# A change to a kernel

A Trainium2 kernel in Tile for eight cores. Each change is traced through the code before it is run; then its result is given, and at the end why.

## The inputs

From the reference program:

~~~python
kernel_name = 'mk_metaformer_d1_conv_nchw512_r4_e4b340'
~~~

The reference program's inputs, by name, type and shape, before any split over the cores:

~~~text
x: bfloat16 [16, 128, 32, 32]
L0_conv_Wq: bfloat16 [8, 128, 16]
L0_conv_Wk: bfloat16 [8, 128, 16]
L0_conv_Wv: bfloat16 [8, 128, 16]
L0_conv_Wproj: bfloat16 [128, 128]
L0_conv_bproj: bfloat16 [128]
L0_ffn_w_gating: bfloat16 [128, 16]
L0_ffn_w1: bfloat16 [16, 128, 512]
L0_ffn_w2: bfloat16 [16, 512, 128]
~~~

## The kernel

This version passes the check below. Lines that stand in the diff are not repeated here, as marked.

~~~python
import numpy as np
import concourse.bass as bass
from concourse import mybir
F32 = mybir.dt.float32
BF = mybir.dt.bfloat16
U32 = mybir.dt.uint32
ALU = mybir.AluOpType
ACTF = mybir.ActivationFunctionType
AX = mybir.AxisListType
def input_shard_spec():
    return {"x": (("core_a", "core_b", "hbm"), None, None, None)}
def _consts():
    import ml_dtypes
    k = np.arange(128)
    ident = np.eye(128)
    upper = (k[:, None] < k[None, :]).astype(np.float32)
    ones = np.ones((128, 128))
    sel = (k[:, None] == 32 * (k[None, :] // 32) + 16).astype(np.float32)
    iota = np.tile(np.arange(256)[None, :], (128, 1))
    cb = np.concatenate([ident, upper, ones, sel, iota], axis=1).astype(ml_dtypes.bfloat16)
    ebase = np.tile(256.0 * np.arange(16)[None, :], (128, 1))
    kb = (k % 32 == 16).astype(np.float32)[:, None]
    mhalf = np.full((128, 8), -0.5)
    cf = np.concatenate([ebase, kb, mhalf], axis=1).astype(np.float32)
    return cb, cf
def kernel(tc, ins, outs):
    nc = tc.nc
    out = outs[0]
    x = ins["x"]
    cbn, cfn = _consts()
    cb_d = nc.inline_tensor(cbn, name="cbn")
    cf_d = nc.inline_tensor(cfn, name="cfn")
    from contextlib import ExitStack
    with ExitStack() as es:
        cp = es.enter_context(tc.sbuf_pool(name="const", bufs=1))
        bp = es.enter_context(tc.sbuf_pool(name="batch", bufs=2))
        pp = es.enter_context(tc.sbuf_pool(name="pexp", bufs=6))
        wp = es.enter_context(tc.sbuf_pool(name="work", bufs=2))
        dp = es.enter_context(tc.tile_pool(name="dram", bufs=1, space=bass.MemoryType.DRAM))
        psS = es.enter_context(tc.psum_pool(name="psS", bufs=3))
        psO = es.enter_context(tc.psum_pool(name="psO", bufs=1))
        psM = es.enter_context(tc.psum_pool(name="psM", bufs=1))
        X = [bp.tile([128, 1024], BF, name="X") for _ in range(2)]
        cb = cp.tile([128, 768], BF, name="cb")
        cf = cp.tile([128, 25], F32, name="cf")
        wst = cp.tile([128, 3, 8, 16], BF, name="wst")
        wqk = cp.tile([128, 2, 8, 32], BF, name="wqk")
        wpr = cp.tile([128, 2, 128], BF, name="wpr")
        wgb = cp.tile([128, 16], BF, name="wgb")
# ... lines 50 to 56 stand in the diff
            nc.sync.dma_start(out=X[0][:, hh * 512:(hh + 1) * 512], in_=x[0].rearrange("c h w -> c (h w)")[:, hh * 512:(hh + 1) * 512])
        nc.scalar.dma_start(out=cb[:], in_=cb_d[:])
        for i, n in enumerate(("L0_conv_Wq", "L0_conv_Wk", "L0_conv_Wv")):
            (nc.scalar, nc.sync, nc.sync)[i].dma_start(out=wst[:, i], in_=ins[n].rearrange("h c d -> c h d"))
        nc.scalar.dma_start(out=cf[:], in_=cf_d[:])
        nc.sync.dma_start(out=X[1][:], in_=x[1].rearrange("c h w -> c (h w)"))
        nc.sync.dma_start(out=wgb[:], in_=ins["L0_ffn_w_gating"][:, :])
        for hg in range(2):
            for h in range(4):
                r = (hg * 4 + h) * 16
                nc.sync.dma_start(out=wpr[32 * h:32 * h + 16, hg, :], in_=ins["L0_conv_Wproj"][r:r + 16, :])
        nc.sync.dma_start(out=wpr[16:17, 0, :], in_=ins["L0_conv_bproj"][None, :])
        ident, upper, ones, sel, iota = (cb[:, 0:128], cb[:, 128:256], cb[:, 256:384], cb[:, 384:512], cb[:, 512:768])
        ebase, kb, mhalf = cf[:, 0:16], cf[:, 16:17], cf[:, 17:25]
        nc.gpsimd.tensor_copy(wqk[:, :, :, 0:16], wst[:, 0:2])
        nc.gpsimd.tensor_copy(wgf[:], wgb[:])
        nc.scalar.preload_act_table_set("natural_log_exp_and_others")
        def late_loads(after):
            for hh in range(2):
                d = nc.sync.dma_start(out=w1[:, hh * 8:hh * 8 + 8], in_=ins["L0_ffn_w1"][hh * 8:hh * 8 + 8].rearrange("e d h -> d e h"))
                tc.add_manual_dep(d.ins, after.ins.name, mybir.DependencyInfo(mybir.DependencyClass.Sync, mybir.DependencyReason.DATA), reason="late")
            for hh in range(2):
                d = nc.sync.dma_start(out=w2[:, hh * 8:hh * 8 + 8], in_=ins["L0_ffn_w2"][hh * 8:hh * 8 + 8].rearrange("e (p t) d -> p e t d", t=4))
                tc.add_manual_dep(d.ins, after.ins.name, mybir.DependencyInfo(mybir.DependencyClass.Sync, mybir.DependencyReason.DATA), reason="late")
        vaug = []
        for b in range(2):
            va = bp.tile([128, 8, 8, 32], BF, name="vaug")
# ... lines 84 to 107 stand in the diff
            else:
# ... lines 109 to 161 stand in the diff
                x1c[b] = bp.tile([128, 1024], F32, name="x1c")
                tn[b] = bp.tile([128, 8, 128], BF, name="tn")
                lg[b] = bp.tile([128, 8, 16], F32, name="lg")
                mv2[b] = bp.tile([128, 8, 2], F32, name="mv2")
# ... lines 166 to 272 stand in the diff
                xi_d = xi_ds[b]
                scs = []
                for k in range(2):
# ... lines 276 to 297 stand in the diff
                        for i in range(2):
                            e = ep * 2 + i
                            v.tensor_scalar(out=C[:, j, i, :], in0=iota, scalar1=pc[:, j, e:e + 1], scalar2=gs[:, j, e:e + 1], op0=ALU.is_equal, op1=ALU.mult)
                    ps = mtile([128, 512], F32)
# ... lines 302 to 356 stand in the diff
        zbig = pp.tile([128, 16, 128], BF, name="zbig", bufs=1)
        nc.gpsimd.memset(zbig[:], 0.0)
        xi_ds, eo_ds = {}, {}
        for b in range(2):
            eo_ds[b] = dp.tile([4224, 128], BF, name="eo%d" % b)
            nc.sync.dma_start(out=eo_ds[b][4096:4224, :], in_=zbig[:, 0, :])
        xi_ds[0] = dp.tile([4096, 128], BF, name="xi0")
# ... lines 364 to 372 stand in the diff
        O = {}
        def emit_S(g):
            ps = psS.tile([128, 2, 512], F32, name="s")
            for i, (b, t, hg, s, h) in enumerate(groups[g]):
                nc.tensor.matmul(ps[:, i, :], lhsT=kT[b][32 * h:32 * h + 32, hg, s * 128:(s + 1) * 128], rhs=qT[b][32 * h:32 * h + 32, hg, t * 512:(t + 1) * 512], start=True, stop=True)
            n = len(groups[g])
            p = pp.tile([128, 2, 512], BF, name="P")
            a = nc.scalar.activation(out=p[:, 0:n, :], in_=ps[:, 0:n, :], func=ACTF.Exp)
            if g == 4:
                late_loads(a)
            P[g] = p
        def emit_AV(g):
            p = P.pop(g)
            for i, (b, t, hg, s, h) in enumerate(groups[g]):
                if s == 0 and h == 0:
                    O[b, t, hg] = psO.tile([128, 512], F32, name="o")
                o = O[b, t, hg]
                nc.tensor.matmul(o[32 * h:32 * h + 32, :], lhsT=vaug[b][:, s, hg * 4 + h, :], rhs=p[:, i, :], start=(s == 0), stop=(s == 7))
# ... lines 391 to 411 stand in the diff
            emit_S(0)
            emit_S(1)
            emit_S(2)
            for g in range(0, ng, 2):
                if g > 0:
                    emit_S(g + 2) if g + 2 < ng else None
                if g + 3 < ng:
                    emit_S(g + 3)
# ... lines 420 to 434 stand in the diff
~~~

## The check

Each version is built for the chip and then run in the instruction-level simulator with its race detector on. The run must end, and the outputs must be finite and agree with the reference within bounds. A version can fail by a data race, a semaphore race, a deadlock, NaN or inf, wrong values, a read of memory that it has not written, or a refusal by the build. The simulator fills memory that was never written with NaN and refuses most reads of bytes that still belong to an earlier tile. Tile gives a tile its slot at its first write; tiles of one tag take their slots in the order in which the code first writes them, while other ready work may be reordered; a deadlock over slots is found when the kernel is built. The race detector takes semaphore waits and drains, with what follows from them, as order. Queue order serves between TensorE's matmuls and transposes, except in the row-tile case below; on another engine it does not order a compute instruction's write after an earlier compute instruction's read, whatever the distance. It also counts as data races, when nothing orders them, two engines on one PSUM bank and 32-partition quadrant, reads included; two matmuls from different row tiles of one tiling mode into one bank and quadrant; and two Pool instructions in which different Q7 cores both read or both write the same 16 partitions, the cores being counted from each operand's start partition. A wait on an engine's compute instruction covers its earlier compute instructions. Most reads of SBUF or PSUM bytes last written under another tensor's name are refused, padding included.

## Change 1, to the kernel above

~~~diff
--- before.py
+++ after.py
@@ -50,7 +50,7 @@
         w1 = cp.tile([128, 16, 512], BF, name="w1")
         w2 = cp.tile([128, 16, 4, 128], BF, name="w2")
         wgf = cp.tile([128, 16], F32, name="wgf")
-        wsum = cp.tile([128, 16], F32, name="wsum")
+        wgc = cp.tile([128, 16], F32, name="wgc")
         nc.gpsimd.memset(wqk[:], 0.0)
         nc.gpsimd.memset(wpr[:], 0.0)
         for hh in range(2):
@@ -84,24 +84,30 @@
             (nc.vector if b == 0 else nc.gpsimd).memset(va[:, :, :, 16:32], 1.0)
             vaug.append(va)
         wide = [True]
+        half = [0]
+        mfix = psM.tile([128, 512], F32, name="m")
         def mtile(shape, dt):
+            n = 1
+            for v in shape[1:]:
+                n *= v
             if wide[0]:
-                n = 1
-                for v in shape[1:]:
-                    n *= v
                 t = psS.tile([128, 2048 if dt == BF else 1024], dt, name="s")
-                ap = t[:, 0:n]
-                if len(shape) == 3:
-                    ap = ap.rearrange("p (a b) -> p a b", a=shape[1])
-                elif len(shape) == 4:
-                    ap = ap.rearrange("p (a b c) -> p a b c", a=shape[1], b=shape[2])
-                return ap
-            return psM.tile(shape, dt, name="m")[:]
+            else:
+                half[0] ^= 1
+                t = mfix[:, half[0] * 256:half[0] * 256 + 256]
+                if dt == BF:
+                    t = t.bitcast(BF)
+            ap = t[:, 0:n]
+            if len(shape) == 3:
+                ap = ap.rearrange("p (a b) -> p a b", a=shape[1])
+            elif len(shape) == 4:
+                ap = ap.rearrange("p (a b c) -> p a b c", a=shape[1], b=shape[2])
+            return ap
         qT, kT, XT = [None, None], [None, None], [None, None]
         def rstd_of(mv, n, eps, name, use_act):
-            ve = wp.tile([128, n], F32, name=name + "v")
-            nc.vector.tensor_scalar(out=ve[:], in0=mv[:, :, 1], scalar1=eps, scalar2=None, op0=ALU.add)
-            rs = wp.tile([128, n], F32, name=name + "r")
+            ve = wp.tile([128, n], F32, name=name + "_ve")
+            nc.vector.tensor_scalar(out=ve[:], in0=mv, scalar1=eps, scalar2=None, op0=ALU.add)
+            rs = wp.tile([128, n], F32, name=name + "_rs")
             if use_act:
                 nc.scalar.activation(out=rs[:], in_=ve[:], func=ACTF.Ln)
                 nc.scalar.activation(out=rs[:], in_=rs[:], func=ACTF.Exp, scale=-0.5)
@@ -109,53 +115,65 @@
                 nc.gpsimd.tensor_tensor(out=rs[:], in0=ve[:], in1=mhalf[:, 0:n], op=ALU.pow)
             return rs
         def prologue(b):
-            tp = mtile([128, 1024], BF)
-            for j in range(8):
-                nc.tensor.transpose(tp[:, j * 128:(j + 1) * 128], X[b][:, j * 128:(j + 1) * 128], ident)
-                if j == 3:
-                    yield 1
             XT[b] = bp.tile([128, 8, 128], BF, name="XT")
-            nc.vector.tensor_copy(XT[b][:].rearrange("p j c -> p (j c)"), tp[:])
-            yield
+            qT[b] = bp.tile([128, 2, 1024], BF, name="qT")
+            kT[b] = bp.tile([128, 2, 1024], BF, name="kT")
+            w = wide[0]
+            nj = 8 if w else 4
+            for j0 in range(0, 8, nj):
+                tp = mtile([128, nj * 128], BF)
+                for j in range(nj):
+                    nc.tensor.transpose(tp[:, j * 128:(j + 1) * 128], X[b][:, (j0 + j) * 128:(j0 + j + 1) * 128], ident)
+                nc.vector.tensor_copy(XT[b][:, j0:j0 + nj].rearrange("p j c -> p (j c)"), tp)
+                yield 0.45, 0
             st = wp.tile([128, 8, 6], F32, name="st")
             mv = wp.tile([128, 8, 2], F32, name="mv")
             for j in range(8):
                 nc.vector.bn_stats(out=st[:, j, :], in_=XT[b][:, j, :])
                 nc.vector.bn_aggr(out=mv[:, j, :], in_=st[:, j, :])
-            rs = rstd_of(mv, 8, 1e-6, "p", b == 0)
+                yield 0.35, 0
+            rs = rstd_of(mv[:, :, 1], 8, 1e-6, "p", b == 0)
+            yield 0.1, 0 if w else 3
             xs = bp.tile([128, 8, 128], BF, name="xs")
             for j in range(8):
                 nc.vector.tensor_scalar(out=xs[:, j, :], in0=XT[b][:, j, :], scalar1=mv[:, j, 0:1], scalar2=rs[:, j:j + 1], op0=ALU.subtract, op1=ALU.mult)
+                yield 0.15, 2 if j == 7 else 0
             xsf = xs[:].rearrange("p j c -> p (j c)")
-            qT[b] = bp.tile([128, 2, 1024], BF, name="qT")
-            kT[b] = bp.tile([128, 2, 1024], BF, name="kT")
+            cw = 1024 if w else 256
             for hg in range(2):
                 for which in range(2):
-                    for c in range(2):
-                        ps = mtile([128, 512], F32)
-                        nc.tensor.matmul(ps[:], lhsT=wqk[:, which, hg * 4:hg * 4 + 4, :].rearrange("p h d -> p (h d)"), rhs=xsf[:, c * 512:(c + 1) * 512], start=True, stop=True)
+                    for c in range(0, 1024, cw):
+                        ps = mtile([128, cw], F32)
+                        for c2 in range(0, cw, 512):
+                            n = min(512, cw)
+                            nc.tensor.matmul(ps[:, c2:c2 + n], lhsT=wqk[:, which, hg * 4:hg * 4 + 4, :].rearrange("p h d -> p (h d)"), rhs=xsf[:, c + c2:c + c2 + n], start=True, stop=True)
                         if which == 0:
-                            nc.vector.tensor_scalar(out=qT[b][:, hg, c * 512:(c + 1) * 512], in0=ps[:], scalar1=0.25, scalar2=None, op0=ALU.mult)
+                            nc.vector.tensor_scalar(out=qT[b][:, hg, c:c + cw], in0=ps, scalar1=0.25, scalar2=None, op0=ALU.mult)
+                        elif w:
+                            nc.scalar.activation(out=kT[b][:, hg, c:c + cw], in_=ps, func=ACTF.Identity, bias=kb)
                         else:
-                            nc.vector.tensor_scalar(out=kT[b][:, hg, c * 512:(c + 1) * 512], in0=ps[:], scalar1=kb, scalar2=None, op0=ALU.add)
-                        yield
-            for jj in range(2):
-                ps = mtile([128, 4, 8, 16], F32)
-                for j in range(4):
-                    nc.tensor.matmul(ps[:, j].rearrange("p h d -> p (h d)"), lhsT=xs[:, jj * 4 + j, :], rhs=wst[:, 2].rearrange("p h d -> p (h d)"), start=True, stop=True)
-                nc.vector.tensor_copy(vaug[b][:, jj * 4:jj * 4 + 4, :, 0:16], ps[:])
-                yield
+                            nc.vector.tensor_scalar(out=kT[b][:, hg, c:c + cw], in0=ps, scalar1=kb, scalar2=None, op0=ALU.add)
+                        yield 0.4, 0
+            nv = 4 if w else 2
+            for jj in range(0, 8, nv):
+                ps = mtile([128, nv, 128], F32)
+                for j in range(nv):
+                    nc.tensor.matmul(ps[:, j], lhsT=xs[:, jj + j, :], rhs=wst[:, 2].rearrange("p h d -> p (h d)"), start=True, stop=True)
+                nc.vector.tensor_copy(vaug[b][:, jj:jj + nv, :, 0:16], ps.rearrange("p j (h d) -> p j h d", h=8))
+                yield 0.4, 0
         On = {}
         x1T, x1c, tn, lg, mv2, rs2 = {}, {}, {}, {}, {}, {}
         def norm_o(b, tcn, hg, osb):
-            den = mtile([128, 512], F32)
-            nc.tensor.matmul(den[:], lhsT=sel, rhs=osb[:], start=True, stop=True)
             o = wp.tile([128, 512], BF, name="On%d" % hg)
-            rc = wp.tile([128, 512], F32, name="rc")
-            nc.vector.reciprocal(rc[:], den[:])
-            nc.vector.tensor_tensor(out=o[:], in0=osb[:], in1=rc[:], op=ALU.mult)
             On[b, tcn, hg] = o
-            yield
+            cw = 512 if wide[0] else 256
+            for c in range(0, 512, cw):
+                den = mtile([128, cw], F32)
+                nc.tensor.matmul(den, lhsT=sel, rhs=osb[:, c:c + cw], start=True, stop=True)
+                rc = wp.tile([128, cw], F32, name="rc")
+                nc.vector.reciprocal(rc[:], den)
+                nc.vector.tensor_tensor(out=o[:, c:c + cw], in0=osb[:, c:c + cw], in1=rc[:], op=ALU.mult)
+                yield 0.65, 0 if c + cw < 512 else 2
         def post(b, tcn):
             if tcn == 0:
                 x1T[b] = bp.tile([128, 8, 128], F32, name="x1T")
@@ -166,107 +184,115 @@
                 rs2[b] = bp.tile([128, 8], F32, name="rs2")
             o = [On[b, tcn, 0], On[b, tcn, 1]]
             j0 = tcn * 4
-            pa = mtile([128, 512], F32)
-            for hg in range(2):
-                nc.tensor.matmul(pa[:], lhsT=wpr[:, hg, :], rhs=o[hg][:], start=(hg == 0), stop=(hg == 1))
-            nc.vector.tensor_tensor(out=x1T[b][:, j0:j0 + 4, :].rearrange("p j c -> p (j c)"), in0=pa[:], in1=XT[b][:, j0:j0 + 4, :].rearrange("p j c -> p (j c)"), op=ALU.add)
-            yield
-            pb = mtile([128, 4, 128], F32)
-            for j in range(4):
+            nj = 4 if wide[0] else 2
+            for ja in range(0, 4, nj):
+                pa = mtile([128, nj * 128], F32)
                 for hg in range(2):
-                    nc.tensor.matmul(pb[:, j, :], lhsT=o[hg][:, j * 128:(j + 1) * 128], rhs=wpr[:, hg, :], start=(hg == 0), stop=(hg == 1))
-                if j == 1:
-                    yield 1
-            nc.vector.tensor_tensor(out=x1c[b][:, tcn * 512:(tcn + 1) * 512], in0=pb[:].rearrange("p j c -> p (j c)"), in1=X[b][:, tcn * 512:(tcn + 1) * 512], op=ALU.add)
-            yield
+                    nc.tensor.matmul(pa, lhsT=wpr[:, hg, :], rhs=o[hg][:, ja * 128:(ja + nj) * 128], start=(hg == 0), stop=(hg == 1))
+                nc.vector.tensor_tensor(out=x1T[b][:, j0 + ja:j0 + ja + nj, :].rearrange("p j c -> p (j c)"), in0=pa, in1=XT[b][:, j0 + ja:j0 + ja + nj, :].rearrange("p j c -> p (j c)"), op=ALU.add)
+                yield 0.45, 0
+            for ja in range(0, 4, nj):
+                pb = mtile([128, nj, 128], F32)
+                for j in range(nj):
+                    for hg in range(2):
+                        nc.tensor.matmul(pb[:, j, :], lhsT=o[hg][:, (ja + j) * 128:(ja + j + 1) * 128], rhs=wpr[:, hg, :], start=(hg == 0), stop=(hg == 1))
+                nc.vector.tensor_tensor(out=x1c[b][:, (j0 + ja) * 128:(j0 + ja + nj) * 128], in0=pb.rearrange("p j c -> p (j c)"), in1=X[b][:, (j0 + ja) * 128:(j0 + ja + nj) * 128], op=ALU.add)
+                yield 0.45, 0
             st = wp.tile([128, 4, 6], F32, name="st2")
             for j in range(4):
                 nc.vector.bn_stats(out=st[:, j, :], in_=x1T[b][:, j0 + j, :])
                 nc.vector.bn_aggr(out=mv2[b][:, j0 + j, :], in_=st[:, j, :])
-            ve = wp.tile([128, 4], F32, name="ve2")
-            nc.vector.tensor_scalar(out=ve[:], in0=mv2[b][:, j0:j0 + 4, 1], scalar1=1e-5, scalar2=None, op0=ALU.add)
-            nc.gpsimd.tensor_tensor(out=rs2[b][:, j0:j0 + 4], in0=ve[:], in1=mhalf[:, 0:4], op=ALU.pow)
-            for j in range(j0, j0 + 4):
-                nc.vector.tensor_scalar(out=tn[b][:, j, :], in0=x1T[b][:, j, :], scalar1=mv2[b][:, j, 0:1], scalar2=rs2[b][:, j:j + 1], op0=ALU.subtract, op1=ALU.mult)
+                yield 0.35, 0
+            rs = rstd_of(mv2[b][:, j0:j0 + 4, 1], 4, 1e-5, "q", wide[0])
+            nc.gpsimd.tensor_copy(rs2[b][:, j0:j0 + 4], rs[:])
             pl = mtile([128, 4, 16], F32)
             for j in range(4):
-                if j == 2:
-                    yield 1
-                nc.tensor.matmul(pl[:, j, :], lhsT=x1c[b][:, (j0 + j) * 128:(j0 + j + 1) * 128], rhs=wgf[:], start=True, stop=True)
-            nc.vector.tensor_copy(lg[b][:, j0:j0 + 4, :], pl[:])
-            yield
+                nc.tensor.matmul(pl[:, j, :], lhsT=x1c[b][:, (j0 + j) * 128:(j0 + j + 1) * 128], rhs=wgc[:], start=True, stop=True)
+            nc.vector.tensor_copy(lg[b][:, j0:j0 + 4, :], pl)
+            yield 0.7, 1
+            for j in range(j0, j0 + 4):
+                nc.vector.tensor_scalar(out=tn[b][:, j, :], in0=x1T[b][:, j, :], scalar1=mv2[b][:, j, 0:1], scalar2=rs[:, j - j0:j - j0 + 1], op0=ALU.subtract, op1=ALU.mult)
+                yield 0.2, 0
         def bc(ap, shape):
-            return ap.unsqueeze(2).to_broadcast(shape)
+            return ap.unsqueeze(len(shape) - 1).to_broadcast(shape)
         def moe(b):
             S3 = [128, 8, 16]
+            S4 = [128, 8, 2, 16]
             v = nc.vector
-            mean = mv2[b][:, :, 0]
-            t0 = wp.tile(S3, F32, name="g0")
-            v.tensor_tensor(out=t0[:], in0=wsum[:].unsqueeze(1).to_broadcast(S3), in1=bc(mean, S3), op=ALU.mult)
-            l2 = wp.tile(S3, F32, name="g1")
-            v.tensor_tensor(out=l2[:], in0=lg[b][:], in1=t0[:], op=ALU.subtract)
+            l2 = lg[b]
             m1 = wp.tile([128, 8], F32, name="m1")
             v.tensor_reduce(out=m1[:], in_=l2[:], axis=AX.X, op=ALU.max)
-            d = wp.tile(S3, F32, name="gd")
+            d = wp.tile(S3, F32, name="gd", bufs=1)
             v.tensor_tensor(out=d[:], in0=l2[:], in1=bc(m1[:], S3), op=ALU.subtract)
-            mk = wp.tile([128, 8, 2, 16], BF, name="mk")
+            mk = wp.tile(S4, BF, name="mk")
             v.tensor_scalar(out=mk[:, :, 0, :], in0=d[:], scalar1=0.0, scalar2=None, op0=ALU.is_ge)
-            d2 = wp.tile(S3, F32, name="gd2")
+            yield 0.6, 0
+            d2 = wp.tile(S3, F32, name="gd2", bufs=1)
             v.scalar_tensor_tensor(out=d2[:], in0=mk[:, :, 0, :], scalar=-1e30, in1=d[:], op0=ALU.mult, op1=ALU.add)
             m2 = wp.tile([128, 8], F32, name="m2")
             v.tensor_reduce(out=m2[:], in_=d2[:], axis=AX.X, op=ALU.max)
             v.tensor_tensor(out=mk[:, :, 1, :], in0=d2[:], in1=bc(m2[:], S3), op=ALU.is_ge)
-            dr = wp.tile(S3, F32, name="gdr")
-            v.tensor_tensor(out=dr[:], in0=d[:], in1=bc(rs2[b][:], S3), op=ALU.mult)
-            ee = wp.tile(S3, F32, name="gee")
+            yield 0.6, 0
+            dr = wp.tile(S3, F32, name="gdr", bufs=1)
+            nc.gpsimd.tensor_tensor(out=dr[:], in0=d[:], in1=bc(rs2[b][:], S3), op=ALU.mult)
+            m2r = wp.tile([128, 8], F32, name="m2r")
+            nc.gpsimd.tensor_tensor(out=m2r[:], in0=m2[:], in1=rs2[b][:], op=ALU.mult)
+            yield 0.1, 3
+            ee = wp.tile(S3, F32, name="gee", bufs=1)
             nc.scalar.activation(out=ee[:], in_=dr[:], func=ACTF.Exp)
-            m2r = wp.tile([128, 8], F32, name="m2r")
-            v.tensor_tensor(out=m2r[:], in0=m2[:], in1=rs2[b][:], op=ALU.mult)
             e2 = wp.tile([128, 8], F32, name="e2")
             nc.scalar.activation(out=e2[:], in_=m2r[:], func=ACTF.Exp)
-            z = wp.tile([128, 8], F32, name="z")
-            v.tensor_reduce(out=z[:], in_=ee[:], axis=AX.X, op=ALU.add)
-            dn = wp.tile([128, 8], F32, name="dn")
-            v.scalar_tensor_tensor(out=dn[:], in0=z[:], scalar=1e-9, in1=e2[:], op0=ALU.mult, op1=ALU.add)
-            v.tensor_scalar(out=dn[:], in0=dn[:], scalar1=1.0, scalar2=None, op0=ALU.add)
-            gg = wp.tile([128, 2, 8], F32, name="gg")
-            v.reciprocal(gg[:, 0, :], dn[:])
-            v.tensor_tensor(out=gg[:, 1, :], in0=gg[:, 0, :], in1=e2[:], op=ALU.mult)
-            pos = mtile([128, 9, 32], F32)
+            pos = mtile([128, 8, 32], F32)
             v8 = mk[:].rearrange("p j k e -> p j (k e)")
             nc.tensor.matmul(pos[:, 0:8, :], lhsT=upper, rhs=v8, start=True, stop=False, skip_group_check=True)
             for j in range(7):
                 n = 7 - j
                 nc.tensor.matmul(pos[:, j + 1:8, :], lhsT=ones, rhs=v8[:, j, :].unsqueeze(1).to_broadcast([128, n, 32]), start=False, stop=(j == 6), skip_group_check=True)
+            pv = wp.tile(S4, F32, name="pv", bufs=1)
+            v.tensor_copy(pv[:].rearrange("p j k e -> p j (k e)"), pos)
+            yield 0.6, 0
+            pt = mtile([128, 16], F32)
             for j in range(8):
-                nc.tensor.matmul(pos[:, 8, :], lhsT=ones, rhs=v8[:, j, :], start=False, stop=(j == 7), skip_group_check=True)
-            pv = wp.tile([128, 9, 2, 16], F32, name="pv")
-            v.tensor_copy(pv[:].rearrange("p j k e -> p j (k e)"), pos[:])
+                nc.tensor.matmul(pt, lhsT=ones, rhs=mk[:, j, 0, :], start=(j == 0), stop=(j == 7))
             cnt = wp.tile([128, 16], F32, name="cnt")
-            v.tensor_scalar(out=cnt[:], in0=pv[:, 8, 0, :], scalar1=256.0, scalar2=None, op0=ALU.min)
-            v.tensor_tensor(out=pv[:, 0:8, 1, :], in0=pv[:, 0:8, 1, :], in1=cnt[:].unsqueeze(1).to_broadcast(S3), op=ALU.add)
-            pm = wp.tile([128, 2, 8, 16], F32, name="pm")
-            for k in range(2):
-                v.scalar_tensor_tensor(out=pm[:, k], in0=pv[:, 0:8, k, :], scalar=1.0, in1=mk[:, :, k, :], op0=ALU.add, op1=ALU.mult)
-            pc = wp.tile(S3, F32, name="pc")
-            v.tensor_tensor(out=pc[:], in0=pm[:, 0], in1=pm[:, 1], op=ALU.add)
-            v.tensor_scalar(out=pc[:], in0=pc[:], scalar1=-1.0, scalar2=None, op0=ALU.add)
-            gt = wp.tile([128, 2, 8, 16], F32, name="gt")
-            for k in range(2):
-                v.tensor_tensor(out=gt[:, k], in0=mk[:, :, k, :], in1=bc(gg[:, k, :], S3), op=ALU.mult)
-            gs = wp.tile(S3, F32, name="gs")
-            v.tensor_tensor(out=gs[:], in0=gt[:, 0], in1=gt[:, 1], op=ALU.add)
-            ixf = wp.tile([128, 2, 8], F32, name="ixf")
-            for k in range(2):
-                q = wp.tile(S3, F32, name="ixa")
-                v.tensor_scalar(out=q[:], in0=pv[:, 0:8, k, :], scalar1=255.5, scalar2=1e6, op0=ALU.is_ge, op1=ALU.mult)
-                v.tensor_tensor(out=q[:], in0=q[:], in1=pv[:, 0:8, k, :], op=ALU.add)
-                v.tensor_tensor(out=q[:], in0=q[:], in1=ebase.unsqueeze(1).to_broadcast(S3), op=ALU.add)
-                v.tensor_tensor(out=q[:], in0=q[:], in1=mk[:, :, k, :], op=ALU.mult)
-                v.tensor_reduce(out=ixf[:, k, :], in_=q[:], axis=AX.X, op=ALU.add)
-            ix = wp.tile([128, 2, 8], U32, name="ix")
+            v.tensor_scalar(out=cnt[:], in0=pt, scalar1=256.0, scalar2=None, op0=ALU.min)
+            yield 0.4, 0
+            v.tensor_tensor(out=pv[:, :, 1, :], in0=pv[:, :, 1, :], in1=cnt[:].unsqueeze(1).to_broadcast(S3), op=ALU.add)
+            z = wp.tile([128, 8], F32, name="z")
+            v.tensor_reduce(out=z[:], in_=ee[:], axis=AX.X, op=ALU.add)
+            dn = wp.tile([128, 8], F32, name="dn")
+            v.scalar_tensor_tensor(out=dn[:], in0=z[:], scalar=1e-9, in1=e2[:], op0=ALU.mult, op1=ALU.add)
+            yield 0.6, 0
+            v.tensor_scalar(out=dn[:], in0=dn[:], scalar1=1.0, scalar2=None, op0=ALU.add)
+            gg = wp.tile([128, 2, 8], F32, name="gg")
+            v.reciprocal(gg[:, 0, :], dn[:])
+            v.tensor_tensor(out=gg[:, 1, :], in0=gg[:, 0, :], in1=e2[:], op=ALU.mult)
+            yield 0.4, 0
+            if b == 1:
+                pm = wp.tile(S4, F32, name="pm", bufs=1)
+                v.scalar_tensor_tensor(out=pm[:], in0=pv[:], scalar=1.0, in1=mk[:], op0=ALU.add, op1=ALU.mult)
+                pc = wp.tile(S3, F32, name="pc", bufs=1)
+                v.tensor_tensor(out=pc[:], in0=pm[:, :, 0], in1=pm[:, :, 1], op=ALU.add)
+                v.tensor_scalar(out=pc[:], in0=pc[:], scalar1=-1.0, scalar2=None, op0=ALU.add)
+                gt = wp.tile([128, 2, 8, 16], F32, name="gt", bufs=1)
+                for k in range(2):
+                    v.tensor_tensor(out=gt[:, k], in0=mk[:, :, k, :], in1=bc(gg[:, k, :], S3), op=ALU.mult)
+                gs = wp.tile(S3, F32, name="gs", bufs=1)
+                v.tensor_tensor(out=gs[:], in0=gt[:, 0], in1=gt[:, 1], op=ALU.add)
+                yield 1, 0
+            g = nc.gpsimd
+            q = wp.tile(S4, F32, name="ixa", bufs=1)
+            g.tensor_scalar(out=q[:], in0=pv[:], scalar1=255.5, scalar2=1e6, op0=ALU.is_ge, op1=ALU.mult)
+            g.tensor_tensor(out=q[:], in0=q[:], in1=pv[:], op=ALU.add)
+            q2 = wp.tile(S4, F32, name="ixb", bufs=1)
+            g.tensor_tensor(out=q2[:], in0=q[:], in1=ebase.unsqueeze(1).to_broadcast([128, 16, 16]).rearrange("p (j k) e -> p j k e", k=2), op=ALU.add)
+            g.tensor_tensor(out=q2[:], in0=q2[:], in1=mk[:], op=ALU.mult)
+            yield 0.1, 3
+            ixf = wp.tile([128, 8, 2], F32, name="ixf")
+            v.tensor_reduce(out=ixf[:], in_=q2[:], axis=AX.X, op=ALU.add)
+            ix = wp.tile([128, 8, 2], U32, name="ix")
             v.tensor_scalar(out=ix[:], in0=ixf[:], scalar1=4096.0, scalar2=None, op0=ALU.min)
-            yield
+            yield 0.5, 0
             eo_d = eo_ds[b]
             xg = bp.tile([128, 16, 256], BF, name="xg")
             if b == 0:
@@ -276,22 +302,28 @@
                     for j in range(8):
                         tg = wp.tile([128, 128], BF, name="tg", bufs=4)
                         v.tensor_scalar(out=tg[:], in0=tn[b][:, j, :], scalar1=gg[:, k, j:j + 1], scalar2=None, op0=ALU.mult)
-                        d = nc.gpsimd.indirect_dma_start(out=xi_d[0:4096, :], out_offset=bass.IndirectOffsetOnAxis(ap=ix[:, k, j:j + 1], axis=0), in_=tg[:], in_offset=None, bounds_check=4095, oob_is_err=False)
+                        dd = nc.gpsimd.indirect_dma_start(out=xi_d[0:4096, :], out_offset=bass.IndirectOffsetOnAxis(ap=ix[:, j, k:k + 1], axis=0), in_=tg[:], in_offset=None, bounds_check=4095, oob_is_err=False)
                         for q in scs:
-                            tc.declare_no_dep(d.ins, q.ins, reason="scatters write distinct rows")
-                        scs.append(d)
-                    yield
+                            tc.declare_no_dep(dd.ins, q.ins, reason="scatters write distinct rows")
+                        scs.append(dd)
+                        yield 0.1, 1
+                yield 0, 3
+                xrs = []
+                for ep in range(8):
+                    xr = wp.tile([128, 2, 2, 128], BF, name="xr", bufs=5)
+                    dd = nc.sync.dma_start(out=xr[:].rearrange("p e s d -> p (e s) d"), in_=xi_d[ep * 512:(ep + 1) * 512, :].rearrange("(q p) d -> p q d", p=128))
+                    for q in scs:
+                        tc.add_manual_dep(dd.ins, q.ins.name, mybir.DependencyInfo(mybir.DependencyClass.Sync, mybir.DependencyReason.DATA), reason="scattered rows")
+                    xrs.append(xr)
+                yield 0, 5
             for ep in range(8):
                 if b == 0:
-                    xr = wp.tile([128, 2, 2, 128], BF, name="xr", bufs=3)
-                    d = nc.sync.dma_start(out=xr[:].rearrange("p e s d -> p (e s) d"), in_=xi_d[ep * 512:(ep + 1) * 512, :].rearrange("(q p) d -> p q d", p=128))
-                    for q in scs:
-                        tc.add_manual_dep(d.ins, q.ins.name, mybir.DependencyInfo(mybir.DependencyClass.Sync, mybir.DependencyReason.DATA), reason="scattered rows")
+                    xr = xrs[ep]
                     ps = mtile([128, 512], BF)
                     for q in range(4):
                         nc.tensor.transpose(ps[:, q * 128:(q + 1) * 128], xr[:, q // 2, q % 2, :], ident)
-                    v.tensor_copy(xg[:, 2 * ep:2 * ep + 2, :].rearrange("p i c -> p (i c)"), ps[:])
-                    yield
+                    v.tensor_copy(xg[:, 2 * ep:2 * ep + 2, :].rearrange("p i c -> p (i c)"), ps)
+                    yield 0.5, 0
                 else:
                     C = wp.tile([128, 8, 2, 256], BF, name="C", bufs=1)
                     for j in range(8):
@@ -302,55 +334,64 @@
                     for j in range(8):
                         nc.tensor.matmul(ps[:], lhsT=tn[b][:, j, :], rhs=C[:, j].rearrange("p i c -> p (i c)"), start=(j == 0), stop=(j == 7))
                     nc.scalar.activation(out=xg[:, 2 * ep:2 * ep + 2, :].rearrange("p i c -> p (i c)"), in_=ps[:], func=ACTF.Copy)
-                    yield
-            for ep in range(8):
-                hTs = []
-                for i in range(2):
-                    e = ep * 2 + i
-                    hT = wp.tile([128, 4, 256], BF, name="hT", bufs=4)
-                    hTs.append(hT)
-                    for hh in range(2):
-                        ph = mtile([128, 2, 256], F32)
-                        for q in range(2):
-                            h = hh * 2 + q
-                            nc.tensor.matmul(ph[:, q, :], lhsT=w1[:, e].rearrange("p (c t) -> p t c", t=4)[:, h, :], rhs=xg[:, e, :], start=True, stop=True)
-                        if b == 1 and hh == 0:
-                            nc.scalar.activation(out=hT[:, 2 * hh:2 * hh + 2, :], in_=ph[:], func=ACTF.Relu)
-                        else:
-                            v.tensor_scalar(out=hT[:, 2 * hh:2 * hh + 2, :], in0=ph[:], scalar1=0.0, scalar2=None, op0=ALU.max)
-                        yield
-                po = mtile([128, 4, 128], F32)
-                for i in range(2):
-                    e = ep * 2 + i
-                    for q in range(2):
-                        for h in range(4):
-                            nc.tensor.matmul(po[:, 2 * i + q, :], lhsT=hTs[i][:, h, q * 128:(q + 1) * 128], rhs=w2[:, e, h, :], start=(h == 0), stop=(h == 3))
-                        if i == 0 or q == 0:
-                            yield 1
-                eo = wp.tile([128, 4, 128], BF, name="eo")
-                v.tensor_copy(eo[:], po[:])
-                nc.sync.dma_start(out=eo_d[ep * 512:(ep + 1) * 512, :].rearrange("(q p) d -> p q d", p=128), in_=eo[:])
-                yield
+                    yield 1, 0
+            hTs = {}
+            def w1_part(e):
+                hT = wp.tile([128, 4, 256], BF, name="hT", bufs=4)
+                hTs[e] = hT
+                nh = 4 if wide[0] else 1
+                for h0 in range(0, 4, nh):
+                    ph = mtile([128, nh, 256], F32)
+                    for q in range(nh):
+                        nc.tensor.matmul(ph[:, q, :], lhsT=w1[:, e].rearrange("p (c t) -> p t c", t=4)[:, h0 + q, :], rhs=xg[:, e, :], start=True, stop=True)
+                    if wide[0] and e % 2:
+                        nc.scalar.activation(out=hT[:, h0:h0 + nh, :], in_=ph, func=ACTF.Relu)
+                    else:
+                        v.tensor_scalar(out=hT[:, h0:h0 + nh, :], in0=ph, scalar1=0.0, scalar2=None, op0=ALU.max)
+                    yield 0.4, 0
+            eos = {}
+            def w2_part(e):
+                hT = hTs.pop(e)
+                po = mtile([128, 2, 128], F32)
+                for q in range(2):
+                    for h in range(4):
+                        nc.tensor.matmul(po[:, q, :], lhsT=hT[:, h, q * 128:(q + 1) * 128], rhs=w2[:, e, h, :], start=(h == 0), stop=(h == 3))
+                if e % 2 == 0:
+                    eos[e // 2] = wp.tile([128, 4, 128], BF, name="eo")
+                eo = eos[e // 2]
+                v.tensor_copy(eo[:, 2 * (e % 2):2 * (e % 2) + 2, :], po)
+                if e % 2 == 1:
+                    ep = e // 2
+                    nc.sync.dma_start(out=eo_d[ep * 512:(ep + 1) * 512, :].rearrange("(q p) d -> p q d", p=128), in_=eo[:])
+                yield 0.8, 0
+            for e in range(17):
+                if e < 16:
+                    yield from w1_part(e)
+                if e > 0:
+                    yield from w2_part(e - 1)
+            yield 0, 2
             G = bp.tile([128, 8, 2, 128], BF, name="G")
             for j in range(8):
                 for k in range(2):
-                    nc.gpsimd.indirect_dma_start(out=G[:, j, k, :], out_offset=None, in_=eo_d[:], in_offset=bass.IndirectOffsetOnAxis(ap=ix[:, k, j:j + 1], axis=0))
-                yield
+                    nc.gpsimd.indirect_dma_start(out=G[:, j, k, :], out_offset=None, in_=eo_d[:], in_offset=bass.IndirectOffsetOnAxis(ap=ix[:, j, k:k + 1], axis=0))
+                yield 0, 2
+            yield 0, 4
             fin = bp.tile([128, 1024], BF, name="fin")
-            for c in range(2):
-                pf = mtile([128, 4, 128], F32)
-                for j in range(4):
+            nj = 4 if wide[0] else 2
+            for c in range(0, 8, nj):
+                pf = mtile([128, nj, 128], F32)
+                for j in range(nj):
                     for k in range(2):
-                        nc.tensor.matmul(pf[:, j, :], lhsT=G[:, c * 4 + j, k, :], rhs=ident, start=(k == 0), stop=(k == 1))
-                v.tensor_tensor(out=fin[:, c * 512:(c + 1) * 512], in0=pf[:].rearrange("p j c -> p (j c)"), in1=x1c[b][:, c * 512:(c + 1) * 512], op=ALU.add)
-                yield
+                        nc.tensor.matmul(pf[:, j, :], lhsT=G[:, c + j, k, :], rhs=ident, start=(k == 0), stop=(k == 1))
+                v.tensor_tensor(out=fin[:, c * 128:(c + nj) * 128], in0=pf.rearrange("p j c -> p (j c)"), in1=x1c[b][:, c * 128:(c + nj) * 128], op=ALU.add)
+                yield 0.5, 0
             every = cp.tile([128, 8, 1024], BF, name="every")
             with tc.collective(replica_groups=[list(range(8))], shared_outs=[every[:]], sems=1) as cc:
                 (recv,) = cc.sems
                 cc.remote_dma_broadcast_einops(every[:], fin[:], remote_sem=recv, repeat="R p f -> S p R f")
                 cc.wait_inc(recv, 16, acquire=[every[:]])
             nc.sync.dma_start(out=out.rearrange("(r b) c h w -> b c r (h w)", b=2)[b], in_=every[:])
-            yield
+            yield 0, 0
         for _ in prologue(0):
             pass
         ws = mtile([128, 16], F32)
@@ -364,9 +405,9 @@
         for q in range(2):
             nc.sync.dma_start(out=xi_ds[0][q * 2048:(q + 1) * 2048, :].rearrange("(q p) d -> p q d", p=128), in_=zbig[:])
         onesf = cp.tile([128, 128], F32, name="onesf")
-        nc.gpsimd.memset(onesf[:], 1.0)
-        nc.tensor.matmul(ws[:], lhsT=onesf[:], rhs=wgf[:], start=True, stop=True)
-        nc.vector.tensor_copy(wsum[:], ws[:])
+        nc.gpsimd.memset(onesf[:], 1.0 / 128)
+        nc.tensor.matmul(ws, lhsT=onesf[:], rhs=wgf[:], start=True, stop=True)
+        nc.vector.tensor_tensor(out=wgc[:], in0=wgf[:], in1=ws, op=ALU.subtract)
         blocks = [(b, t, hg, s, h) for b in range(2) for t in range(2) for hg in range(2) for s in range(8) for h in range(4)]
         groups = [blocks[i:i + 2] for i in range(0, len(blocks), 2)]
         P = {}
@@ -391,21 +432,36 @@
                 if s == 7 and h == 3:
                     osb = wp.tile([128, 512], BF, name="osb")
                     nc.vector.tensor_copy(osb[:], O.pop((b, t, hg))[:])
-                    front.append(norm_o(b, t, hg, osb))
+                    add(norm_o(b, t, hg, osb), True)
                     if hg == 1:
-                        front.append(post(b, t))
-        from collections import deque
-        front, back = deque(), deque()
-        back.append(prologue(1))
-        held = [None]
-        def step():
-            for dq in ((held[0],) if held[0] else (front, back)):
-                while dq:
-                    try:
-                        held[0] = dq if next(dq[0]) else None
-                        return
-                    except StopIteration:
-                        dq.popleft()
+                        add(post(b, t), True, (lambda: moe(0)) if (b, t) == (0, 1) else None)
+        gens = []
+        now = [0]
+        debt = [0.0]
+        def add(gen, front_, then=None):
+            (gens.insert(nfront(), [gen, now[0] + 1, True, then]) if front_ else gens.append([gen, now[0], False, then]))
+        def nfront():
+            return sum(1 for q in gens if q[2])
+        def pump(budget):
+            now[0] += 1
+            debt[0] = max(debt[0] - budget, -budget)
+            while debt[0] < 0:
+                for q in list(gens):
+                    blocked = q[2] and any(r[2] for r in gens[:gens.index(q)])
+                    if q[1] <= now[0] and not blocked:
+                        try:
+                            c, dl = next(q[0])
+                        except StopIteration:
+                            gens.remove(q)
+                            if q[3]:
+                                add(q[3](), False)
+                            break
+                        debt[0] += c
+                        q[1] = now[0] + dl
+                        break
+                else:
+                    return
+        add(prologue(1), False)
         ng = len(groups)
         wide[0] = False
         with tc.manual_schedule(engines={mybir.EngineType.PE}):
@@ -420,15 +476,11 @@
                 if g > 0:
                     emit_AV(g - 1)
                 emit_AV(g)
-                step()
-                step()
-                if g == 66:
-                    back.append(moe(0))
+                pump(0.8)
+                pump(0.8)
             emit_AV(ng - 1)
         wide[0] = True
-        while front:
-            step()
+        while gens:
+            pump(5)
         for _ in moe(1):
             pass
-        while back:
-            step()
~~~

### Trace

1. Hunks in order.
   - `wsum` becomes `wgc`, [128,16] F32 in `cp`.
   - `mtile`: outside `wide` it now returns alternating 256-column halves of one permanent psM tile `mfix` (one bank), bitcast for BF. Inside `wide` it still takes psS tiles.
   - `rstd_of` takes an AP and uses new tags.
   - `prologue`, `norm_o` and `post` are cut into pieces of at most 1 KiB PSUM when narrow, and yield (cost, delay).
   - `moe`: the mean correction goes, `pos` is 8x32 plus a separate `pt`, several tags get `bufs=1`, some work moves to Pool, and `ix` becomes [128,8,2].
   - All eight `xr` loads come before the transposes, with `bufs=5`.
   - w1/w2 are split per expert; the final add is split.
   - `wgc` = `wgf` minus its column mean.
   - The deque stepper becomes `pump`.

2. PSUM space. psS is 3 x 4096 B = 6 banks, psO is 1, psM is 1: 8 in all. `mfix` is the only tile of tag "m", so no slot is waited for. Narrow requests:
   - Transposes: 4*128 BF = 1024 B.
   - `cw=256`, `nv*128=256`, `nj*128=256` and `[nh=1,256]`: 1024 B each.
   - `pos` 8*32 = 256 columns, `pt` 16, `pl` 64.
   
   Each fits a half. The old 9x32 = 288 would not have, which is why `pt` is separate. Wide requests reach 1024 F32, and each matmul there stays within 512 columns of one bank (`c2` step 512; `q` step 256).

3. Do the two halves collide in one bank? `half[0] ^= 1` gives 256..511 first, then 0..255. A PE write to one half and a VectorE read of the other touch the same bank and quadrants. Both are views of the one tensor `mfix`, and Tile orders same-bank pairs of two engines within a tensor, so VectorE's read and the next PE write are serialised. The halves buy little overlap, but no conflict remains.

4. Does a `start=True` in one half cut a group open in the other? The Trainium skill's PSUM page says the flag clears bits over the whole bank. So no narrow generator may yield with a group open.
   - `prologue`: transposes, copy, yield. QK matmul, evacuation, yield. V matmuls, copy, yield.
   - `norm_o`: matmul, reciprocal, multiply, yield.
   - `post`: each `hg` pair finishes, then the add, then yield.
   - `moe`: `pos` takes 8 matmuls, `tensor_copy(pv...)`, yield. `pt` takes 8 matmuls and `min`, then yield.
   - w1, w2 and `pf` follow the same pattern.
   
   PE order is held by `manual_schedule` while narrow. No group is cut.

5. Can a generator change width midway? `w`, `cw`, `nj` and `nh` are taken before their loops. A narrow w1 piece finishing after the flip asks psS for [128,1,256] and writes `h0:h0+1`, which is consistent. `moe(1)` uses a 512-column F32 `ps`, and only runs after `wide[0] = True`.

6. `pump` by hand. At g=0, debt is -0.8; prologue(1) pays 0.45 twice and debt becomes 0.1. The next pump gives -0.7. The cost of prologue(1) is 0.9+2.8+0.1+1.2+6.4+1.6 = 13.0. Image 1 starts at block 128, group 64, first read by `emit_S(g + 2)` at g=62. By then 31 trips supply about 49.6. Front work so far is three `norm_o` at 1.3 and one `post` at about 4.7, roughly 9. Prologue(1) ends in time, so `kT[1]`, `qT[1]` and `vaug[1]` are written earlier in code.

7. Slots for `osb` (2) and `On` (2). A new `osb` comes every 16 groups, hence 16 pumps. `norm_o` needs a few, `post` perhaps eight; front items are served first and in order. The third `osb` is written after the first is consumed. `moe(0)` is appended only when post(0,1) stops, so its `lg`, `rs2` and `tn` exist. At the end `while gens: pump(5)` advances `now`, so delays expire.

8. `xr`: eight DMAs, five slots. The sixth load waits for release of xr0, whose last reader is the ep=0 transposes, later in code. Do those need the sixth load? They read `xrs[0]` and `ident` and write `mfix`; the VectorE copy into `xg` needs nothing more. PE order places ep=0 before ep=5, and no PE work between depends on xr5..xr7. Sync loads of later slots follow the freeing transposes; SP work such as `eo` stores comes after all of `xg`. The chain is xr0, transpose 0, xr5, transpose 5: acyclic.

9. Other tags. `hT` has 4 slots with two live. `eo` has 2, each filled by two experts and then stored. The `bufs=1` tags in `moe` are reused only by `moe(1)`, whose code begins after `moe(0)` ended. `ixb` adds 1 KiB and two `xr` add 2 KiB, while `gd`, `gee`, `pm`, `gt`, `pv` and `rc` shrink by more and `g0`, `g1` vanish. Space falls.

10. Values of the gate. `onesf` is 1/128, so `ws` holds the column mean and `wgc = wgf - ws`. Then x·wgc = x·wg - mean(x)·sum(wg), exactly the removed `t0` correction. `rs2` is positive and enters through `dr` and `m2r` as before. `wgc` is written before `post` reads it.

11. Values of the dispatch. `pt` sums `mk[:, j, 0, :]` over 8 j with first and last flags; `cnt` is capped at 256 and added to slot 1 of `pv`, as before. `q2` = (overflow*1e6 + position + 256e)*mk, reduced over e; min 4096 selects the zero row for the gather and is dropped by the scatter bound. `ix[:, j, k:k+1]` matches its new shape in both scatter and gather. `pc` and `gs` are built only for b=1, their only user.

12. Engine legality. The new Pool operands `d`, `rs2`, `m2`, `pv`, `q`, `ebase` and `mk` are all SBUF, which respects Pool's ban on PSUM. Each starts at partition 0, so each core keeps its own 16 partitions. The wide ACT reads of PSUM into `kT` write BF to SBUF with F32 bias `kb`. The bitcast view has 512 BF columns, and transposes write whole even runs; the skill's odd-count hazard does not arise.

13. Weighing. No certain fault appears. The riskiest new access is the shared-bank `mfix`, closed by same-tensor bank tracking and by evacuation before every yield. Second is `xr` with five slots, closed by the acyclic chain of step 8. The remaining doubt is builder acceptance of the bitcast slice and of the slot order. The forecast is that the check passes.

Verdict before the run: it passes the check (chance of passing: 76 in 100).

### Result

The version passed the check.

## Why change 1 passed

A near version was refused by the build:

~~~text
ValueError: Not enough space for pool "work" with 55.75 kb per partition, max_allocated=0 in MemoryType.SB. There was 54.125 kb per partition left
Pool allocated at kernel.py:46
~~~

From that version to this one (the hunks that bear on the fault; 3 others are left out):

~~~diff
--- before.py
+++ after.py
@@ -40,5 +40,5 @@
         psS = es.enter_context(tc.psum_pool(name="psS", bufs=3))
         psO = es.enter_context(tc.psum_pool(name="psO", bufs=1))
-        psM = es.enter_context(tc.psum_pool(name="psM", bufs=2))
+        psM = es.enter_context(tc.psum_pool(name="psM", bufs=1))
         X = [bp.tile([128, 1024], BF, name="X") for _ in range(2)]
         cb = cp.tile([128, 768], BF, name="cb")
@@ -85,4 +85,6 @@
             vaug.append(va)
         wide = [True]
+        half = [0]
+        mfix = psM.tile([128, 512], F32, name="m")
         def mtile(shape, dt):
             n = 1
@@ -92,5 +94,8 @@
                 t = psS.tile([128, 2048 if dt == BF else 1024], dt, name="s")
             else:
-                t = psM.tile([128, 512 if dt == BF else 256], dt, name="m")
+                half[0] ^= 1
+                t = mfix[:, half[0] * 256:half[0] * 256 + 256]
+                if dt == BF:
+                    t = t.bitcast(BF)
             ap = t[:, 0:n]
             if len(shape) == 3:
@@ -101,7 +106,7 @@
         qT, kT, XT = [None, None], [None, None], [None, None]
         def rstd_of(mv, n, eps, name, use_act):
-            ve = wp.tile([128, n], F32, name=name + "v")
+            ve = wp.tile([128, n], F32, name=name + "_ve")
             nc.vector.tensor_scalar(out=ve[:], in0=mv, scalar1=eps, scalar2=None, op0=ALU.add)
-            rs = wp.tile([128, n], F32, name=name + "r")
+            rs = wp.tile([128, n], F32, name=name + "_rs")
             if use_act:
                 nc.scalar.activation(out=rs[:], in_=ve[:], func=ACTF.Ln)
@@ -218,10 +223,10 @@
             m1 = wp.tile([128, 8], F32, name="m1")
             v.tensor_reduce(out=m1[:], in_=l2[:], axis=AX.X, op=ALU.max)
-            d = wp.tile(S3, F32, name="gd")
+            d = wp.tile(S3, F32, name="gd", bufs=1)
             v.tensor_tensor(out=d[:], in0=l2[:], in1=bc(m1[:], S3), op=ALU.subtract)
             mk = wp.tile(S4, BF, name="mk")
             v.tensor_scalar(out=mk[:, :, 0, :], in0=d[:], scalar1=0.0, scalar2=None, op0=ALU.is_ge)
             yield 0.6, 0
-            d2 = wp.tile(S3, F32, name="gd2")
+            d2 = wp.tile(S3, F32, name="gd2", bufs=1)
             v.scalar_tensor_tensor(out=d2[:], in0=mk[:, :, 0, :], scalar=-1e30, in1=d[:], op0=ALU.mult, op1=ALU.add)
             m2 = wp.tile([128, 8], F32, name="m2")
@@ -229,10 +234,10 @@
             v.tensor_tensor(out=mk[:, :, 1, :], in0=d2[:], in1=bc(m2[:], S3), op=ALU.is_ge)
             yield 0.6, 0
-            dr = wp.tile(S3, F32, name="gdr")
+            dr = wp.tile(S3, F32, name="gdr", bufs=1)
             nc.gpsimd.tensor_tensor(out=dr[:], in0=d[:], in1=bc(rs2[b][:], S3), op=ALU.mult)
             m2r = wp.tile([128, 8], F32, name="m2r")
             nc.gpsimd.tensor_tensor(out=m2r[:], in0=m2[:], in1=rs2[b][:], op=ALU.mult)
             yield 0.1, 3
-            ee = wp.tile(S3, F32, name="gee")
+            ee = wp.tile(S3, F32, name="gee", bufs=1)
             nc.scalar.activation(out=ee[:], in_=dr[:], func=ACTF.Exp)
             e2 = wp.tile([128, 8], F32, name="e2")
@@ -244,5 +249,5 @@
                 n = 7 - j
                 nc.tensor.matmul(pos[:, j + 1:8, :], lhsT=ones, rhs=v8[:, j, :].unsqueeze(1).to_broadcast([128, n, 32]), start=False, stop=(j == 6), skip_group_check=True)
-            pv = wp.tile(S4, F32, name="pv")
+            pv = wp.tile(S4, F32, name="pv", bufs=1)
             v.tensor_copy(pv[:].rearrange("p j k e -> p j (k e)"), pos)
             yield 0.6, 0
@@ -265,20 +270,20 @@
             yield 0.4, 0
             if b == 1:
-                pm = wp.tile(S4, F32, name="pm")
+                pm = wp.tile(S4, F32, name="pm", bufs=1)
                 v.scalar_tensor_tensor(out=pm[:], in0=pv[:], scalar=1.0, in1=mk[:], op0=ALU.add, op1=ALU.mult)
-                pc = wp.tile(S3, F32, name="pc")
+                pc = wp.tile(S3, F32, name="pc", bufs=1)
                 v.tensor_tensor(out=pc[:], in0=pm[:, :, 0], in1=pm[:, :, 1], op=ALU.add)
                 v.tensor_scalar(out=pc[:], in0=pc[:], scalar1=-1.0, scalar2=None, op0=ALU.add)
-                gt = wp.tile([128, 2, 8, 16], F32, name="gt")
+                gt = wp.tile([128, 2, 8, 16], F32, name="gt", bufs=1)
                 for k in range(2):
                     v.tensor_tensor(out=gt[:, k], in0=mk[:, :, k, :], in1=bc(gg[:, k, :], S3), op=ALU.mult)
-                gs = wp.tile(S3, F32, name="gs")
+                gs = wp.tile(S3, F32, name="gs", bufs=1)
                 v.tensor_tensor(out=gs[:], in0=gt[:, 0], in1=gt[:, 1], op=ALU.add)
                 yield 1, 0
             g = nc.gpsimd
-            q = wp.tile(S4, F32, name="ixa")
+            q = wp.tile(S4, F32, name="ixa", bufs=1)
             g.tensor_scalar(out=q[:], in0=pv[:], scalar1=255.5, scalar2=1e6, op0=ALU.is_ge, op1=ALU.mult)
             g.tensor_tensor(out=q[:], in0=q[:], in1=pv[:], op=ALU.add)
-            q2 = wp.tile(S4, F32, name="ixb")
+            q2 = wp.tile(S4, F32, name="ixb", bufs=1)
             g.tensor_tensor(out=q2[:], in0=q[:], in1=ebase.unsqueeze(1).to_broadcast([128, 16, 16]).rearrange("p (j k) e -> p j k e", k=2), op=ALU.add)
             g.tensor_tensor(out=q2[:], in0=q2[:], in1=mk[:], op=ALU.mult)
@@ -306,5 +311,5 @@
                 xrs = []
                 for ep in range(8):
-                    xr = wp.tile([128, 2, 2, 128], BF, name="xr", bufs=8)
+                    xr = wp.tile([128, 2, 2, 128], BF, name="xr", bufs=5)
                     dd = nc.sync.dma_start(out=xr[:].rearrange("p e s d -> p (e s) d"), in_=xi_d[ep * 512:(ep + 1) * 512, :].rearrange("(q p) d -> p q d", p=128))
                     for q in scs:
~~~

The easiest place to break was SBUF space in `wp`, opened with `bufs=2`. The near version asked 55.75 KiB of the 54.125 left, 1.625 KiB too much; that limit is stated by the message. This version writes `bufs=1` on eleven `moe` tags. `gd`, `gd2`, `gdr`, `gee`, `pc` and `gs` save 512 B each; `pv`, `pm`, `gt`, `ixa` and `ixb` save 1024 B each: 8 KiB together. `xr` goes from `bufs=8` to `bufs=5`, 1024 B a slot: 3 KiB. About 44.75 KiB remains, plus the small new tag `p_ve`. Either cut alone would have fitted.

One slot is enough because each of these tags takes at most one tile per `moe`, and `moe(1)` is traced after `while gens` has emptied. Five `xr` slots do not lock up, since the transposes that free the first slot need no later load. Renaming to `"_ve"` keeps `rstd_of`'s tile, which has the pool's `bufs=2`, out of `moe`'s tag `pv`, now with `bufs=1`; before, `"p"` + `"v"` gave that same tag.

PSUM was a second likely refusal, not run and not named by the message. `psM` with `bufs=2` beside six `psS` banks and one `psO` makes nine bank-sized slots of eight. `mfix` with `bufs=1` makes eight; its halves are safe because each group is finished and evacuated before a yield.

On a chip. No chip run of this version is shown, and a pass in the simulator leaves that open.

The trace in hindsight. The forecast was right. Steps 2, 4, 8 and 9 decided it: eight PSUM banks, no accumulation group open at a yield, an acyclic `xr` chain, and falling space. One step is partly false. Step 9 says "`gd`, `gee`, `pm`, `gt`, `pv` and `rc` shrink": `rc` does not. The last `norm_o` first runs after `wide[0] = True`, so it takes `cw` = 512, and the tag keeps 2048 B a slot. The conclusion holds without it: about 8.25 KiB goes and about 3 KiB comes. The trace did not notice that the old `rstd_of` name met the tag `pv`. The pass settles step 13's doubt over the bitcast slice and the slot order in the build and simulator. Step 7's "perhaps eight" was an estimate.

To carry over. When work tiles are added or widened in a pool with a `bufs=2` default, add up bytes times slots per tag at the largest shape any call takes, look for generated names that collide with another tag, and count PSUM slots in whole banks.
